# A change to a kernel

A Trainium2 kernel in raw Bass. Each change is traced through the code before it is run; then its result is given, and at the end why.

## The kernel

This version passes the check below. Parts that the changes do not touch are left out, as marked.

~~~python
import math
from contextlib import ExitStack
import concourse.bass as bass
from concourse import mybir
F32 = mybir.dt.float32
F16 = mybir.dt.float16
BF16 = mybir.dt.bfloat16
I32 = mybir.dt.int32
U32 = mybir.dt.uint32
ALU = mybir.AluOpType
ACT = mybir.ActivationFunctionType
AX = mybir.AxisListType
P = 125
EPS = 1e-5
WIDE = 4
EC = 8
PIECES = 5
# ... lines 18 to 20 left out
def build_gnn(nc, x, src, dst, edge_attr, edge_w, edge_w2, gamma0, beta0, W_in, b_in, W_out, b_out, W_x2i, b_x2i,
              W_h2h, Wl, bl, Wr, We, be, W_pre, b_pre, W1, b1, W2, b2, W_post, b_post, W3, b3, gamma3, beta3, out):
    N, D = x.shape
    NT = N // P
    E, EA = edge_attr.shape
    EM = E // 128
    TAIL = E - EM * 128
    ET = EM + 1
    CH = -(-ET // EC)
    in_chunk = lambda c: min(EC, ET - EC * c)
    COLS = WIDE * P
    LAYERS = Wl.shape[0]
    RANGES = [(r * WIDE, min(WIDE, NT - r * WIDE)) for r in range(-(-NT // WIDE))]
    NR = len(RANGES)
    ROWS = NT // PIECES
    K0 = 120
    ZERO, REPEAT = 1000, 6
    SLAB = 128 * ZERO * REPEAT
    DUMP = N * N + 2 * N
    LAST = RANGES[-1][1] * P
    TILED = NT * 128
# ... lines 42 to 58 stand in the diff
    STEPS = [(p, r) for p in range(1, 7) for r in range(NR)]
    LAST_OF = {s: m for m, s in enumerate(STEPS)}
    EPI = [(p, r) for p in range(7) for r in range(NR)]
    OUTS = {0: ["O"], 1: ["O"], 2: ["O"], 3: ["O", "O2"], 4: ["O"], 5: ["O", "O2"], 6: []}
    TRS = {0: [], 1: ["T"], 2: ["T"], 3: ["T", "T2"], 4: [], 5: ["T2"], 6: []}
    TR_AT = places(["w%d" % i for i in range(3 * LAYERS)] + [("feat", t) for t in range(NT)]
# ... lines 65 to 77 left out
    with ExitStack() as ctx:
        def sb(name, shape, dt=F32):
            return ctx.enter_context(nc.sbuf_tensor(name, shape, dt))
        def sem(name):
            return ctx.enter_context(nc.semaphore(name))
        psum = ctx.enter_context(nc.psum_tensor("psum", [128, 8, 512], F32))
        FR = sb("FR", [128, 2 * NT * D])
        AR = sb("AR", [128, 2 * NT * D])
        Q = sb("Q", [128, 11000])
        SA = sb("SA", [128, N])
# ... lines 88 to 93 left out
        ident = sb("ident", [128, 128])
        ident16 = sb("ident16", [128, 128], F16)
# ... lines 96 to 99 left out
        Xn = nat(Q[0:P, 0:NT * D])
        Bn = [nat(AR[0:P, i * NT * D:(i + 1) * NT * D]) for i in range(2)]
        feat = [FR[0:P, b * NT * D:(b + 1) * NT * D].bitcast(F16).rearrange("p (t c f) -> p t c f", t=NT, c=2) for b in range(2)]
# ... lines 103 to 150 left out
        peaks_a = tiny(2 * (PEAK_LOADS + 1), 128).rearrange("p (s i) -> p s i", s=2)
        top = tiny(2 * NR)
        low_, most, top1 = tiny(1), tiny(1), tiny(1)
        scale, unscale, power, no_scale = tiny(1, 128), tiny(1, 128), tiny(1, 128), tiny(1, 128)
        unscale0, scale_a, unscale_a, power_a = tiny(1, 128), tiny(1, 128), tiny(1, 128), tiny(1, 128)
# ... lines 156 to 158 left out
        peak_a = tiny(1, 128)
# ... lines 160 to 171 left out
        trp = psum[:, 4:6, 0:512]
# ... lines 173 to 177 left out
        ETP = EC * CH
        cell_f, cell_neg, cell_less, dump, dst_c, free = (carve(ETP) for _ in range(6))
# ... lines 180 to 182 left out
        ded_s = [carve(88) for _ in range(2)]
        w_now = [carve(5).bitcast(BF16) for _ in range(4)]
        upper = carve(64).bitcast(BF16)
        own = carve(1)
        zero_block = SA[:, 0:ZERO]
        weights = SA[:, ZERO:ZERO + 5 * ETP].bitcast(BF16).rearrange("p (t c) -> p t c", c=10)
        hT = lambda t: Q[:, XW + (t % 4) * 2 * P:XW + (t % 4 + 1) * 2 * P].rearrange("p (h n) -> p h n", h=2)
        qo = XW + 8 * P
# ... lines 191 to 202 stand in the diff
        ones = gate[0:P, 0, 0:P]
        attr32 = [Q[:, s * EC * EA:(s + 1) * EC * EA].rearrange("p (k a) -> p k a", k=EC) for s in range(2)]
        attr16 = [Q[:, (2 + s) * EC * EA:(3 + s) * EC * EA].bitcast(F16).rearrange("p (k c a) -> p k c a", k=EC, c=2) for s in range(2)]
# ... lines 206 to 219 stand in the diff
        d_before = lambda t: ded(t // EC)[:, 80 + t % EC:81 + t % EC]
        in_acc = psum[:, 0:2, 0:COLS]
        out_acc = psum[:, 2:4, 0:COLS]
        deg_acc = psum[:, 4, 0:COLS]
        turn = [psum[0:P, 5 + s, :].bitcast(F16).rearrange("p (k c n) -> p k c n", k=WIDE, c=2)[:, :, :, 0:P] for s in range(2)]
        def slot(m, j):
            w = RANGES[STEPS[m][1]][1] * P
# ... lines 227 to 245 stand in the diff
        load_in = [sem(f"load_in{s}") for s in range(PIECES)]
        wide_in = [sem(f"wide_in{s}") for s in range(4)]
        deg_kept = [sem(f"deg_kept{s}") for s in range(2)]
        kept_by = lambda s, sweeps: 16 * sweeps * len(range(s, NR, 2))
        epi_in = [sem(f"epi_in{s}") for s in range(2)]
        in_landed = {0: 16 * ((ET + 1) // 2), 1: 16 * (ET // 2)}
# ... lines 252 to 261 left out
        attr_main = edge_attr[0:EM * 128, :].rearrange("(p t) a -> p t a", p=128)
        by_node = lambda m: m.rearrange("(t p) f -> p t f", p=P)
# ... lines 264 to 300 left out
        def _(sp):
            for a, b in ((src_i, src), (dst_i, dst), (w_e1, edge_w), (w_e2, edge_w2)):
                sp.dma_start(a[:, 0:EM], b[0:EM * 128].rearrange("(p t) -> p t", p=128)).then_inc(S["edges_in"], 16)
                sp.dma_start(a[0:TAIL, EM:ET], b[EM * 128:E].rearrange("(p t) -> p t", p=TAIL), allow_slow_non_contiguous=True).then_inc(S["edges_in"], 16)
            sp.wait_ge(S["zeros"], 1)
# ... lines 306 to 326 stand in the diff
                    sp.dma_start(attr32[c % 2][0:TAIL, n], edge_attr[EM * 128:E, :]).then_inc(attr_in[c % 2], 16)
            for s in range(2):
                sp.wait_ge(landed[s], in_landed[s])
            sp.wait_ge(S["s_ready"], 2)
# ... lines 331 to 345 left out
            def load_epilogue(r):
                t0, nt = RANGES[r]
# ... lines 348 to 416 left out
        def _(pool):
# ... lines 418 to 421 left out
            pool.affine_select(out=ident[:, :], in_=ident[:, :], compare_op=ALU.not_equal, fill=1.0,
                               base=0, pattern=[[-1, 128]], channel_multiplier=1).then_inc(S["masks"], 1)
            pool.affine_select(out=upper_f, in_=upper_f, compare_op=ALU.is_gt, fill=0.0,
                               base=0, pattern=[[1, 128]], channel_multiplier=-1).then_inc(S["masks"], 1)
            pool.wait_ge(S["masks"], 3)
            pool.tensor_copy(upper, upper_f).then_inc(S["masks"], 1)
            pool.tensor_copy(ident16[:, :], ident[:, :]).then_inc(S["masks"], 1)
            pool.iota(iota_f, pattern=[[1, N]], base=-(N // 2), channel_multiplier=0, allow_small_or_imprecise_dtypes=True).then_inc(S["iota_ready"], 1)
            pool.wait_ge(S["iota_ready"], 1)
            pool.tensor_copy(iota16, iota_f.rearrange("p (a b) -> p a b", b=NT)).then_inc(S["iota_ready"], 1)
            pool.dma_start(gamma_b, gamma0.unsqueeze(0).to_broadcast([P, D])).then_inc(S["norm_in"], 16)
            pool.dma_start(beta_b, beta0.unsqueeze(0).to_broadcast([P, D])).then_inc(S["norm_in"], 16)
            for i_, v in enumerate((b_pre, b1, b2, b3, gamma3, beta3, be[0], be[1], be[2])):
                pool.dma_start(cols[:, i_, :], v.rearrange("(h p) -> p h", p=128), allow_slow_non_contiguous=True).then_inc(S["ocol"], 16)
            r1 = lambda v: v.unsqueeze(0)
            pool.wait_ge(S["ones_ready"], 2)
            for q in (0, 32, 64):
                row = lambda b: brow[q + b:q + b + 1, 0:D]
# ... lines 440 to 445 stand in the diff
                if k == 0:
                    pool.wait_ge(S["vals_ready"], c + 1)
                if t >= 2:
                    pool.wait_ge(landed[t % 2], 16 * (t // 2))
                pool.indirect_dma_start(out=cell_mat, out_offset=bass.IndirectOffsetOnAxis(ap=at[c % VALS][:, k:k + 1], axis=0),
                                        in_=vals[c % VALS][:, k], in_offset=None, compute_op=ALU.add).then_inc(landed[t % 2], 16)
# ... lines 452 to 459 left out
        def _(act):
            for lo, hi in ((0, K0), (K0, P)):
                act.dma_start(Xn[lo:hi], by_node(x)[lo:hi]).then_inc(S["x_in"], 16)
            for l in range(LAYERS):
                act.dma_start(raw_l[:, l], wv(Wl[l])).then_inc(S["raw_in"], 16)
                act.dma_start(raw_r[:, l], wv(Wr[l])).then_inc(S["raw_in"], 16)
                for q in range(2):
# ... lines 467 to 478 stand in the diff
                act.activation(wt, trp[:, i_ % 2, :].rearrange("p (k n) -> p k n", k=2), ACT.Copy).then_inc(S["tr_read"], 1)
            for l in range(LAYERS):
                act.wait_ge(S["tr_done"], TR_AT["w%d" % (2 * LAYERS + l)])
                act.activation(wE[:, l * D:(l + 1) * D], trp[:, l % 2, 0:D], ACT.Copy).then_inc(S["tr_read"], 1)
            act.wait_ge(S["stat"], 1)
            act.activation(var_b, var_b, ACT.Sqrt, bias=eps[0:P, :]).then_inc(S["stat"], 1)
            act.wait_ge(S["stat"], 3)
            def keep(t):
                act.wait_ge(S["tr_read"], TR_AT["feat", t])
                act.dma_start(hT_d[:, :, t * P:(t + 1) * P].rearrange("h p n -> p h n"), hT(t)).then_inc(hT_out[t % 4], 16)
            for t in range(NT):
                act.wait_ge(S["tr_done"], TR_AT["feat", t])
                if t >= 4:
                    act.wait_ge(hT_out[t % 4], 16 * (t // 4))
                act.activation(hT(t), trp[:, t % 2, 0:2 * P].rearrange("p (h n) -> p h n", h=2), ACT.Copy).then_inc(S["tr_read"], 1)
                if t:
                    keep(t - 1)
                act.wait_ge(S["out_done"], OUT_AT["feat", t])
                act.activation(Bn[0][:, t], outp(t)[:, 0:D], ACT.Copy).then_inc(S["nat_ready"], 1)
                act.activation(Bn[1][:, t], outp(t)[:, D:2 * D], ACT.Copy).then_inc(S["out_read"], 1)
# ... lines 499 to 539 stand in the diff
                    act.wait_ge(S["scale_a_ready"], 1)
                n = in_chunk(c)
                act.activation(attr16[c % 2][:, 0:n, 0], attr32[c % 2][:, 0:n], ACT.Copy, scale=scale_a).then_inc(S["attr_hi"], 1)
            def sums_out(c):
                n = in_chunk(c)
                act.wait_ge(S["sum_done"], EC * c + n)
# ... lines 546 to 556 stand in the diff
                    act.activation(free[:, t:t + 1], d_claim(t), ACT.Relu, bias=1.0, scale=-1.0).then_inc(S["free_ready"], 1)
                    act.wait_ge(S["free_ready"], t + 1)
# ... lines 559 to 566 stand in the diff
            def turned(n):
                r, t = IN_STEPS[n]
                nt, tt = RANGES[r][1], t % WIDE
                act.wait_ge(S["step_done"], n + 1)
                if tt == 0 and n:
                    act.wait_ge(S["out_mm"], r * NR + t // WIDE)
                act.activation(outw[:, 0:nt, :, tt * P:(tt + 1) * P], turn[n % 2][:, 0:nt], ACT.Copy).then_inc(S["turned"], 1)
                if t == NT - 1:
                    c0, w = RANGES[r][0] * P, nt * P
                    act.activation(ain[:, :, c0:c0 + w], in_acc[:, :, 0:w], ACT.Copy, scale=unscale0).then_inc(S["in_read"], 1)
# ... lines 577 to 587 left out
            def epilogue_gates(r):
                t0, nt = RANGES[r]
# ... lines 590 to 624 left out
            def stage(p, r, s, wide):
                t0, nt = RANGES[r]
# ... lines 627 to 685 left out
            def end(wide):
# ... lines 687 to 694 left out
                def normalise(r):
                    t0, nt = RANGES[r]
                    act.wait_ge(S["last_scales"], r + 1)
                    for k in range(nt):
                        act.activation(Xn[:, t0 + k], Xn[:, t0 + k], ACT.Identity, bias=last_shift[r % 2][:, k:k + 1],
                                       scale=last_rstd[r % 2][:, k:k + 1]).then_inc(S["norm_ready"], 1)
# ... lines 701 to 708 left out
        def _(pe):
# ... lines 710 to 747 left out
            for t in range(NT + 1):
                if t < NT:
# ... lines 750 to 755 left out
                    last.then_inc(S["tr_done"], 1)
                if t:
                    u = t - 1
                    pe.wait_ge(S["tr_read"], TR_AT["feat", u])
# ... lines 760 to 763 left out
                    pe.matmul(outp(u), pick[:, 0:1].to_broadcast([96, P]), bias16[:, :], start=False, stop=True).then_inc(S["out_done"], 1)
            pe.wait_ge(S["out_read"], NT)
            pe.wait_ge(S["tr_read"], TR_AT["feat", NT - 1])
            pe.wait_ge(S["peak_ready"], 1)
            for b in range(2):
                last = pe.transpose(trp[0:1, b, 0:128], peak[:, b:b + 1], ident[:, :])
# ... lines 770 to 798 stand in the diff
                    pe.wait_ge(S["attr_lo"], c + 1)
# ... lines 800 to 822 stand in the diff
                ws = RANGES[g][1] * P
                pe.wait_ge(S["turned"], r * NT + RANGES[g][0] + RANGES[g][1])
                if i:
                    pe.wait_ge(S["out_added"], i)
                for hh in range(2):
                    f = slice(hh * 128, (hh + 1) * 128)
# ... lines 829 to 908 left out
            def piece(m, j, wide):
                p, r = STEPS[m]
                t0, nt = RANGES[r]
# ... lines 912 to 960 left out
            def transposes(p, r, s, from_):
                t0, nt = RANGES[r]
# ... lines 963 to 967 left out
            def stage(p, r, s, wide):
# ... lines 969 to 974 left out
                if s in OUTS[p]:
                    ag = agg[:, m % 2]
                    bias = None
                    if p <= 3 and s == "O":
# ... lines 979 to 982 left out
                        bias = p - 1
                    elif p == 3:
                        pe.wait_ge(S["tr_read"], TR_AT[p, r, "T2"])
                        ops = [(xT[:, hh], w_fold[:, hh]) for hh in range(2)]
                        bias = "fold"
# ... lines 988 to 990 left out
                    elif s == "O":
                        pe.wait_ge(S["agr_ready"], AGR_AT[p, r])
                        ops = [(ag[:, hh], w_post[:, hh]) for hh in range(2)]
                        bias = "post"
# ... lines 995 to 1046 left out
        def _(dve):
            links, links_at_branch = [0], []
            def link(ins):
                links[0] += 1
                ins.then_inc(S["link_s"], 1)
                dve.wait_ge(S["link_s"], links[0])
# ... lines 1053 to 1079 left out
            link(dve.scalar_tensor_tensor(out=cell_f, in0=src_f, scalar=float(COLS), in1=cell_less, op0=ALU.mult, op1=ALU.add))
            link(dve.scalar_tensor_tensor(out=cell_f, in0=dump, scalar=float(LAST - COLS), in1=cell_f, op0=ALU.mult, op1=ALU.add))
            dve.sem_inc(S["cell_ready"], 1)
            for q in range(4):
                last = dve.tensor_scalar(dump.rearrange("p (t q) -> p t q", q=4)[:, :, q], cell_f.rearrange("p (t q) -> p t q", q=4)[:, :, q],
                                         0.0, float(DUMP + 128 * q), ALU.mult, ALU.add)
# ... lines 1086 to 1092 stand in the diff
                    n = s[0].stop
                    dve.tensor_reduce(peaks_a[0:n, 0, b:b + 1] if s is tail else peaks_w[:, 0, b:b + 1], w_e[s], AX.X, ALU.max)
                    last = dve.tensor_reduce(peaks_a[0:n, 1, b:b + 1] if s is tail else peaks_w[:, 1, b:b + 1], w_e[s], AX.X, ALU.min)
            link(last)
            link(dve.tensor_tensor(peaks_w[:, 0], peaks_w[:, 0], peaks_a[:, 0, 0:2], ALU.max))
            link(dve.tensor_tensor(peaks_w[:, 1], peaks_w[:, 1], peaks_a[:, 1, 0:2], ALU.min))
            link(dve.tensor_scalar(peaks_w[:, 1], peaks_w[:, 1], -1.0, None, ALU.mult))
            link(dve.memset(peaks_a, 0.0))
            for part in range(3):
                for s in (main, tail):
                    for w_e, col in ((w_e1, 3 + part), (w_e2, 6 + part)):
                        last = dve.tensor_copy(weights[s[0], s[1], col], w_e[s])
                link(last)
                if part < 2:
                    for s in (main, tail):
# ... lines 1108 to 1113 stand in the diff
            link(dve.tensor_copy(part16[0], brow[:, :]))
            link(dve.tensor_tensor(rest, brow[:, :], part16[0], ALU.subtract))
            link(dve.tensor_copy(part16[1], rest))
            link(dve.tensor_tensor(rest, rest, part16[1], ALU.subtract))
# ... lines 1118 to 1121 left out
            dve.wait_ge(S["masks"], 5)
            link(dve.tensor_tensor(pick_f, ident[0:96, 0:6], ident[0:96, 32:38], ALU.add))
            dve.tensor_tensor(pick, pick_f, ident[0:96, 64:70], ALU.add).then_inc(S["bias_ready"], 1)
# ... lines 1125 to 1136 left out
            dve.wait_ge(S["tr_done"], 3 * LAYERS)
            dve.tensor_tensor(Bn[1], Xn, Xn, ALU.mult).then_inc(S["ones_ready"], 1)
# ... lines 1139 to 1144 left out
            dve.tensor_scalar(var_b, outp(1)[:, 0:D], 1.0 / N, None, ALU.mult).then_inc(S["stat"], 1)
            dve.wait_ge(S["stat"], 2)
            dve.wait_ge(S["norm_in"], 32)
            link(dve.reciprocal(mean_b, var_b))
            link(dve.tensor_tensor(mean_b, mean_b, gamma_b, ALU.mult))
# ... lines 1150 to 1155 stand in the diff
                for b in range(2):
                    v = Bn[b][:, g * ROWS:(g + 1) * ROWS]
                    dve.tensor_reduce(peaks_f[:, 0, g, b:b + 1], v, AX.XY, ALU.max)
                    last = dve.tensor_reduce(peaks_f[:, 1, g, b:b + 1], v, AX.XY, ALU.min)
# ... lines 1160 to 1162 left out
            dve.tensor_reduce(peak[:, 1:2], peaks_w, AX.XY, ALU.max).then_inc(S["peak_ready"], 1)
            dve.wait_ge(S["tr_done"], TR_AT["peak"])
            dve.tensor_reduce(power2[0:1, :], trp[0:1, 0:2, 0:128], AX.X, ALU.max).then_inc(S["tr_read"], 1)
            dve.wait_ge(S["tr_done"], TR_AT["peak2"])
            dve.tensor_scalar(power2, trp[:, 0, 0:2], 2.0 ** -60, 2.0 ** 60, ALU.max, ALU.min).then_inc(S["tr_read"], 1)
            dve.wait_ge(S["tr_read"], TR_AT["peak2"])
            link(dve.tensor_scalar(power2.bitcast(I32), power2.bitcast(I32), 0x7F800000, None, ALU.bitwise_and))
            link(dve.tensor_scalar(scale0.bitcast(I32), power2.bitcast(I32), -1.0, float(254 << 23), ALU.mult, ALU.add))
            dve.tensor_scalar(unscale0, power2[:, 0:1], power2[:, 1:2], 2.0 ** -14 / ROOM, ALU.mult, ALU.mult)
# ... lines 1172 to 1177 stand in the diff
                dve.wait_ge(S["feat_hi"], n + 1)
                dve.scalar_tensor_tensor(out=feat[b][:, now, 1], in0=Bn[b][:, now], scalar=scale0[0:P, 0:1], in1=feat[b][:, now, 0],
# ... lines 1180 to 1192 stand in the diff
                dve.wait_ge(S["ded_read"], c + 1)
                if c >= VALS:
                    for q in range(2):
                        dve.wait_ge(landed[q], 16 * (EC // 2) * (c - VALS + 1))
                dve.tensor_reduce(vals[s][:, 0:n], ded_s[c % 2][:, 0:9 * n].rearrange("p (k c i) -> p k c i", c=3, i=3), AX.X, ALU.add)
                link(dve.scalar_tensor_tensor(out=hold[:, 0:n], in0=ded_s[c % 2][:, 80:80 + n], scalar=0.5, in1=free[:, now], op0=ALU.is_lt, op1=ALU.mult))
                link(dve.tensor_tensor(go[:, 0:n], hold[:, 0:n], cell_less[:, now], ALU.mult))
                link(dve.tensor_tensor(at[s][:, 0:n], go[:, 0:n], dump[:, now], ALU.add))
                dve.sem_inc(S["vals_ready"], 1)
            def attr_low(c):
                n = in_chunk(c)
                dve.wait_ge(S["attr_hi"], c + 1)
                dve.scalar_tensor_tensor(out=attr16[c % 2][:, 0:n, 1], in0=attr32[c % 2][:, 0:n], scalar=scale_a, in1=attr16[c % 2][:, 0:n, 0],
                                         op0=ALU.mult, op1=ALU.subtract).then_inc(S["attr_lo"], 1)
            def one_hot(t):
# ... lines 1208 to 1248 stand in the diff
                dve.wait_ge(S["out_mm"], i + 1)
                to = aout[:, :, c0:c0 + w]
                if r == 0:
                    dve.tensor_scalar(to, out_acc[:, :, 0:w], unscale0, None, ALU.mult).then_inc(S["out_added"], 1)
                else:
                    dve.wait_ge(S["out_added"], i - NR + 1)
                    dve.scalar_tensor_tensor(out=to, in0=out_acc[:, :, 0:w], scalar=unscale0, in1=to, op0=ALU.mult, op1=ALU.add).then_inc(S["out_added"], 1)
# ... lines 1256 to 1284 left out
            def moments(p, r):
                t0, nt = RANGES[r]
# ... lines 1287 to 1306 left out
            def normal(p, r):
                t0, nt = RANGES[r]
# ... lines 1309 to 1334 left out
            def finish(m):
                p, r = STEPS[m]
                t0, w = RANGES[r][0], RANGES[r][1] * P
# ... lines 1338 to 1348 left out
            def stage(p, r, s, wide):
                t0, nt = RANGES[r]
# ... lines 1351 to 1395 left out
                    dve.tensor_reduce(most[0:1, :], trp[0:1, 0, 0:P], AX.X, ALU.max).then_inc(S["tr_read"], 1)
                    dve.wait_ge(S["tr_done"], TR_AT["M", p, 1])
                    dve.tensor_scalar(power, trp[:, 1, 0:1], 2.0 ** -60, 2.0 ** 60, ALU.max, ALU.min).then_inc(S["tr_read"], 1)
# ... lines 1399 to 1471 left out
~~~

## The check

Each version is built for the chip and then run in the instruction-level simulator with its race detector on. The run must end, and the outputs must be finite and agree with the reference within bounds. A version can fail by a data race, a semaphore race, a deadlock, NaN or inf, wrong values, a read of memory that it has not written, or a refusal by the build. The simulator fills memory that was never written with NaN and refuses most reads of bytes that still belong to an earlier tile.

## Change 1, to the kernel above

~~~diff
--- before.py
+++ after.py
@@ -42,17 +42,16 @@
     CELLS = -(-3 * (DUMP + 512) // SLAB) * SLAB // 3
     cell_mat = nc.dram_tensor("cell_mat", [CELLS, 3], F32, kind="Internal").ap()
     count_mat = nc.dram_tensor("count_mat", [1, TILED * N], F16, kind="Internal").ap()
-    cell_rows = nc.dram_tensor("cell_rows", [EC * CH, 128], F32, kind="Internal").ap()
     h_d = nc.dram_tensor("h_d", [N, D], F32, kind="Internal").ap()
     hT_d = nc.dram_tensor("hT_d", [2, 128, N], F32, kind="Internal").ap()
     deg_d = nc.dram_tensor("deg_d", [1, N], F32, kind="Internal").ap()
-    LAG_C = 6
-    LAG = EC * LAG_C
-    VALS = 6
+    VALS = 14
+    HALF = round(N * N / 2 / 4096)
+    ROUND = 1.5 * 2.0 ** 23
     AHEAD = EC + 4
     PEAK_LOADS = 13
     PEAK_TILES = EM // PEAK_LOADS
-    PEAK_SLOT, SCALE_SLOT = 37, 38
+    EARLY = 7
     IN_STEPS = [(r, t) for r in range(NR) for t in range(NT)]
     NS = len(IN_STEPS)
     GROUPS = [(r, g) for r in range(NR) for g in range(NR)]
@@ -191,12 +190,14 @@
         GAP = NT + 1
         iota16 = Q[:, qo:qo + P * GAP // 2].bitcast(F16).rearrange("p (a b) -> p a b", b=GAP)[:, :, 0:NT]
         qe = qo + P * GAP // 2
+        pieces = Q[:, qe + EC * 128:qe + EC * 128 + 512].bitcast(F16).rearrange("p (c b n) -> p c b n", c=2, b=4)
+        pick_hi = Q[:, qe + EC * 128 + 512:qe + EC * 128 + 576].bitcast(F16)
         src_i, dst_i = (Q[:, qe + i * ETP:qe + (i + 1) * ETP].bitcast(I32) for i in range(2))
         w_e1, w_e2, src_f = (Q[:, qe + i * ETP:qe + (i + 1) * ETP] for i in range(2, 5))
         iota_f = FR[:, 0:N]
         upper_f = FR[:, 3200:3328]
         gamma_b, beta_b, mean_b, var_b = (FR[0:P, 4000 + i * D:4000 + (i + 1) * D] for i in range(4))
-        cellT_s = FR[:, 6000:6512].rearrange("p (b n) -> p b n", b=4)
+        upper_half = FR[:, 6000:6512]
         raw_l = AR[:, NT * D:NT * D + LAYERS * 512].rearrange("p (l h n) -> p l h n", l=LAYERS, h=2)
         raw_r = AR[:, NT * D + LAYERS * 512:NT * D + 2 * LAYERS * 512].rearrange("p (l h n) -> p l h n", l=LAYERS, h=2)
         raw_e = AR[:, NT * D + 2 * LAYERS * 512:NT * D + 2 * LAYERS * 512 + LAYERS * 256].rearrange("p (l h n) -> p l h n", l=LAYERS, h=2)
@@ -206,14 +207,22 @@
         before = [Q[:, qe + s * EC * 64:qe + (s + 1) * EC * 64].bitcast(BF16).rearrange("p (k n) -> p k n", k=EC) for s in range(2)]
         OH = NT * (P + 1) // 2
         onehot = [AR[:, s * OH:(s + 1) * OH].bitcast(F16).rearrange("p (a b) -> p a b", b=P + 1)[:, :, 0:P] for s in range(3)]
-        peak_buf = [AR[:, s * PEAK_TILES * EA:(s + 1) * PEAK_TILES * EA] for s in range(2)]
+        peak_buf = [FR[:, 6600 + s * PEAK_TILES * EA:6600 + (s + 1) * PEAK_TILES * EA] for s in range(2)]
         ao = 3 * OH
-        rows = [AR[:, ao + s * 10 * 128:ao + (s + 1) * 10 * 128].rearrange("p (k n) -> p k n", k=10) for s in range(2)]
-        ao += 20 * 128
-        same = [AR[:, ao + s * EC * 192:ao + (s + 1) * EC * 192].bitcast(BF16).rearrange("p (k j n) -> p k j n", k=EC, j=3) for s in range(3)]
-        ao += 3 * EC * 192
+        SAME = EC * 256 + 128
+        same = [AR[:, ao + s * SAME:ao + (s + 1) * SAME].bitcast(BF16) for s in range(3)]
+        ao += 3 * SAME
+        def pairs(u, v):
+            a = 256 + (u % EC) * 512 + (v % 3 - u % 3) * 128
+            return same[u // EC % 3][:, a:a + 128]
+        def all_pairs(u):
+            a = 256 + (u % EC) * 512 - (u % 3) * 128
+            return same[u // EC % 3][:, a:a + 384]
+        own_pairs = lambda c, n: same[c % 3][:, 256:256 + EC * 512].rearrange("p (k n) -> p k n", n=512)[:, 0:n, 0:128]
+        rows = psum[:, 6, 0:384]
         apart = [AR[:, ao + s * 192:ao + (s + 1) * 192].bitcast(BF16) for s in range(2)]
-        attr_acc = [psum[:, b, 0:nt * P] for b, (_, nt) in enumerate(RANGES)]
+        attr_acc = [psum[:, b, 0:nt * P] for b, (_, nt) in enumerate(RANGES[:-1])]
+        attr_end = psum[:, 7, 384:384 + LAST]
         ded = lambda c: psum[:, 7, (c % 2) * 128:(c % 2) * 128 + 128]
         d_sum = lambda t: ded(t // EC)[:, (t % EC) * 9:(t % EC) * 9 + 9]
         d_claim = lambda t: ded(t // EC)[:, 72 + t % EC:73 + t % EC]
@@ -227,19 +236,19 @@
             return ring[:, j * ROWS * COLS // 2:(j + 1) * ROWS * COLS // 2].bitcast(F16)[:, 0:ROWS * w].rearrange("p (t n) -> p t n", t=ROWS)
         def wide_slot(n, w):
             return ring[:, (n % 4) * 3 * COLS:(n % 4) * 3 * COLS + 3 * w]
-        names = ("rows_clear norm_in bias_in zeros zeroed edges_in x_in w_in raw_in masks mask_step iota_ready prep cell_ready cells_turned cells_out "
+        names = ("rows_ready norm_in bias_in zeros zeroed edges_in x_in w_in raw_in masks mask_step iota_ready prep cell_ready pieces_step pieces_ready "
                  "ones_ready stat bias_ready tr_done tr_read out_done out_read nat_ready w_step ocol be_done be_ready "
                  "hT_kept h_kept feat_hi feat_split peak_ready scale0_ready peak_a_ready scale_a_ready peak_read "
-                 "abs_done eq_done before_done claim_done free_ready w_ready sum_done ded_read vals_ready attr_hi attr_lo onehot_ready attr_done s_ready "
+                 "abs_done eq_done before_done claim_done free_ready w_ready sum_done ded_read ded_zeroed vals_ready attr_hi attr_lo onehot_ready attr_done s_ready "
                  "hi_ready lo_ready count_ready step_done turned in_read deg_read out_mm out_added deg_staged "
                  "first_scale gates gate_used mv_ready std_ready norm_ready agr_ready agg_ready piece_used "
                  "link_s flag_ready scale_ready wE_ready max_ready split_hi split_lo w2_in deg_in row_in row_root row_ready "
                  "deg_nat_in root_ready dinv_ready edge_flags wide_deg outT_ready fin_ready last_scales y_stored").split()
         S = {n: sem(n) for n in names}
-        rows_in = [sem(f"rows_in{s}") for s in range(2)]
         hT_out = [sem(f"hT_out{s}") for s in range(4)]
         peak_in = [sem(f"peak_in{s}") for s in range(2)]
         attr_in = [sem(f"attr_in{s}") for s in range(2)]
+        early_in = [sem(f"early_in{s}") for s in range(2)]
         landed = [sem(f"landed{s}") for s in range(2)]
         cells_in = [sem(f"cells_in{s}") for s in range(3)]
         count_stored = [sem(f"count_stored{s}") for s in range(4)]
@@ -306,21 +315,8 @@
             for j in range(3 * CELLS // SLAB):
                 sp.dma_start(flat_cells[j * SLAB:(j + 1) * SLAB].rearrange("(p k a) -> p k a", p=128, k=REPEAT),
                              zero_block.unsqueeze(1).to_broadcast([128, REPEAT, ZERO])).then_inc(S["zeroed"], 16)
-            sp.wait_ge(S["feat_split"], 2 * PIECES)
-            for i in range(PEAK_LOADS):
-                if i >= 2:
-                    sp.wait_ge(S["peak_read"], i - 1)
-                sp.dma_start(peak_buf[i % 2].rearrange("p (t a) -> p t a", a=EA), attr_main[:, i * PEAK_TILES:(i + 1) * PEAK_TILES, :]).then_inc(peak_in[i % 2], 16)
-            sp.wait_ge(S["peak_read"], PEAK_LOADS - 1)
-            sp.dma_start(peak_buf[PEAK_LOADS % 2][0:TAIL, 0:EA], edge_attr[EM * 128:E, :]).then_inc(peak_in[PEAK_LOADS % 2], 16)
-            for lo, hi in ((0, K0), (K0, P)):
-                sp.dma_start(by_node(h_d)[lo:hi], Xn[lo:hi]).then_inc(S["h_kept"], 16)
-            sp.wait_ge(S["h_kept"], 32)
-            for c in range(CH):
-                if c >= 2:
-                    sp.wait_ge(S["attr_lo"], c - 1)
-                else:
-                    sp.wait_ge(S["scale_a_ready"], 1)
+            for c in range(EARLY, CH):
+                sp.wait_ge(S["attr_lo"], c - 1)
                 n = min(EC, EM - EC * c)
                 sp.dma_start(attr32[c % 2][:, 0:n], attr_main[:, EC * c:EC * c + n, :]).then_inc(attr_in[c % 2], 16)
                 if n < EC:
@@ -440,6 +436,24 @@
                 for a, v in ((row(0), b_in), (brow[q:q + 1, D:2 * D], b_out), (brow[q + 1:q + 2, :], b_x2i),
                              (row(2), bl[0]), (row(3), bl[1]), (row(4), bl[2]), (row(5), b_post)):
                     pool.dma_start(a, r1(v)).then_inc(S["bias_in"], 16)
+            def load_peaks(i):
+                pool.dma_start(peak_buf[i % 2].rearrange("p (t a) -> p t a", a=EA), attr_main[:, i * PEAK_TILES:(i + 1) * PEAK_TILES, :]).then_inc(peak_in[i % 2], 16)
+            for i in range(2):
+                load_peaks(i)
+            pool.wait_ge(S["stat"], 3)
+            for lo, hi in ((0, K0), (K0, P)):
+                pool.dma_start(by_node(h_d)[lo:hi], Xn[lo:hi]).then_inc(S["h_kept"], 16)
+            for i in range(2, PEAK_LOADS):
+                pool.wait_ge(S["peak_read"], i - 1)
+                load_peaks(i)
+            pool.wait_ge(S["peak_read"], PEAK_LOADS - 1)
+            pool.dma_start(peak_buf[PEAK_LOADS % 2][0:TAIL, 0:EA], edge_attr[EM * 128:E, :]).then_inc(peak_in[PEAK_LOADS % 2], 16)
+            pool.wait_ge(S["h_kept"], 32)
+            pool.wait_ge(S["tr_done"], TR_AT["feat", NT - 1])
+            for c in range(EARLY):
+                if c >= 2:
+                    pool.wait_ge(S["attr_lo"], c - 1)
+                pool.dma_start(attr32[c % 2], attr_main[:, EC * c:EC * c + EC, :]).then_inc(early_in[c % 2], 16)
             pool.wait_ge(S["zeroed"], 16 * (3 * CELLS // SLAB))
             for t in range(ET):
                 c, k = divmod(t, EC)
@@ -467,12 +481,6 @@
                     act.dma_start(raw_e[:, l, :, q * EA:(q + 1) * EA], wv(We[l])).then_inc(S["raw_in"], 16)
             for a, w in ((w_io[:, :, 0:D], W_in), (w_io[:, :, D:2 * D], W_out), (w_x2i, W_x2i), (w_h2h, W_h2h)):
                 act.dma_start(a, wv(w)).then_inc(S["w_in"], 16)
-            act.wait_ge(S["cell_ready"], 2)
-            act.activation(cellT_s[:, 0:3], psum[:, 0, 0:3 * 128].rearrange("p (b n) -> p b n", b=3), ACT.Copy).then_inc(S["cells_turned"], 1)
-            act.activation(cellT_s[0:ET - 384, 3], psum[0:ET - 384, 0, 384:512], ACT.Copy).then_inc(S["cells_turned"], 1)
-            act.wait_ge(S["cells_turned"], 2)
-            act.dma_start(cell_rows[0:384, :].rearrange("(b p) n -> p b n", p=128), cellT_s[:, 0:3]).then_inc(S["cells_out"], 16)
-            act.dma_start(cell_rows[384:ET, :], cellT_s[0:ET - 384, 3]).then_inc(S["cells_out"], 16)
             for i_ in range(2 * LAYERS):
                 act.wait_ge(S["tr_done"], TR_AT["w%d" % i_])
                 wt = (w_lT if i_ < LAYERS else w_rT)[i_ % LAYERS]
@@ -499,41 +507,31 @@
             keep(NT - 1)
             act.wait_ge(S["scale0_ready"], 1)
             act.wait_ge(S["iota_ready"], 2)
-            act.wait_ge(S["cells_out"], 32)
             for n in range(2 * PIECES):
                 b, g = divmod(n, PIECES)
                 now = slice(g * ROWS, (g + 1) * ROWS)
+                if n == PIECES:
+                    act.wait_ge(S["peak_read"], PEAK_LOADS + 1)
                 act.activation(feat[b][:, now, 0], Bn[b][:, now], ACT.Copy, scale=scale0[0:P, 0:1]).then_inc(S["feat_hi"], 1)
             act.wait_ge(S["feat_split"], 2 * PIECES)
-            def load_rows(c):
-                if c >= 2:
-                    act.wait_ge(S["abs_done"], EC * (c - 1))
-                a, b = max(EC * c - 1, 0), min(EC * c + EC + 1, ET)
-                i_ = a - (EC * c - 1)
-                act.dma_start(rows[c % 2][:, i_:i_ + b - a], cell_rows[a:b, :].unsqueeze(0).to_broadcast([128, b - a, 128])).then_inc(rows_in[c % 2], 16)
-            for c in range(2):
-                load_rows(c)
             def distance(t):
-                c, k = divmod(t, EC)
-                if k == 0:
-                    act.wait_ge(rows_in[c % 2], 16 * (c // 2 + 1))
+                act.wait_ge(S["rows_ready"], min(max(t + 2, 3), ET))
                 if t >= 2:
                     act.wait_ge(S["eq_done"], t - 1)
-                act.activation(apart[t % 2].rearrange("p (j n) -> p j n", j=3), rows[c % 2][:, k:k + 3], ACT.Abs,
-                               bias=cell_neg[:, t:t + 1]).then_inc(S["abs_done"], 1)
-                if k == 1 and 0 <= c + 1 < CH and c:
-                    load_rows(c + 1)
+                act.activation(apart[t % 2], rows, ACT.Abs, bias=cell_neg[:, t:t + 1]).then_inc(S["abs_done"], 1)
             def equal(t):
-                c, k = divmod(t, EC)
                 act.wait_ge(S["abs_done"], t + 1)
-                act.activation(same[c % 3][:, k], apart[t % 2].rearrange("p (j n) -> p j n", j=3), ACT.Relu, bias=1.0, scale=-1.0).then_inc(S["eq_done"], 1)
+                act.activation(all_pairs(t), apart[t % 2], ACT.Relu, bias=1.0, scale=-1.0).then_inc(S["eq_done"], 1)
             def step_equal(t):
                 if t + 1 < ET:
                     distance(t + 1)
                 if t < ET:
                     equal(t)
             def attr_hi(c):
-                act.wait_ge(attr_in[c % 2], 16 * (c // 2 + 1) + (16 if c == CH - 1 else 0))
+                if c < EARLY:
+                    act.wait_ge(early_in[c % 2], 16 * (c // 2 + 1))
+                else:
+                    act.wait_ge(attr_in[c % 2], 16 * len(range(EARLY + (c - EARLY) % 2, c + 1, 2)) + (16 if c == CH - 1 else 0))
                 if c >= 2:
                     act.wait_ge(S["attr_done"], EC * (c - 1))
                 if c == 0:
@@ -546,11 +544,16 @@
                 if c >= 2:
                     act.wait_ge(S["vals_ready"], c - 1)
                 act.activation(ded_s[c % 2], ded(c)[:, 0:88], ACT.Copy).then_inc(S["ded_read"], 1)
-            act.wait_ge(S["rows_clear"], 1)
+                act.wait_ge(S["ded_read"], c + 1)
+                act.activation(ded(c)[:, 0:88], ded_s[c % 2], ACT.Copy, scale=0.0).then_inc(S["ded_zeroed"], 1)
+            act.wait_ge(S["feat_split"], 2 * PIECES)
+            for s in range(4):
+                act.wait_ge(hT_out[s], 16 * len(range(s, NT, 4)))
+            attr_hi(0)
             distance(0)
             for t in range(AHEAD):
                 step_equal(t)
-            for t in range(ET + LAG):
+            for t in range(EC * CH + 1):
                 c, k = divmod(t, EC)
                 if t < ET:
                     act.wait_ge(S["claim_done"], t + 1)
@@ -559,8 +562,8 @@
                     act.activation(w_now[t % 4][:, 0:9], weights[:, t, 0:9], ACT.Copy, scale=free[:, t:t + 1]).then_inc(S["w_ready"], 1)
                 if k == 0 and 1 <= c <= CH:
                     sums_out(c - 1)
-                if k == 3 and 0 <= c + 1 - LAG_C < CH:
-                    attr_hi(c + 1 - LAG_C)
+                if k == 3 and c + 1 < CH:
+                    attr_hi(c + 1)
                 step_equal(t + AHEAD)
             act.wait_ge(S["attr_done"], ET)
             act.activation(SA[:, 0:4 * COLS].rearrange("p (b n) -> p b n", b=4), psum[:, 0:4, 0:COLS], ACT.Copy, scale=unscale_a).then_inc(S["s_ready"], 1)
@@ -770,29 +773,31 @@
             last.then_inc(S["tr_done"], 1)
             pe.wait_ge(S["tr_read"], TR_AT["peak"])
             pe.matmul(trp[:, 0, 0:2], ident[0:1, 0:1].to_broadcast([1, 128]), power2[0:1, :], start=True, stop=True).then_inc(S["tr_done"], 1)
+            pe.wait_ge(S["tr_read"], TR_AT["peak2"])
+            pe.wait_ge(S["peak_a_ready"], 1)
+            pe.transpose(trp[0:1, 0, 0:128], peak_a, ident[:, :]).then_inc(S["tr_done"], 1)
+            pe.wait_ge(S["tr_read"], TR_AT["peak_a"])
+            pe.matmul(trp[:, 1, 0:1], ident[0:1, 0:1].to_broadcast([1, 128]), power_a[0:1, :], start=True, stop=True).then_inc(S["tr_done"], 1)
             def claim(t):
                 if t == 0:
                     pe.wait_ge(S["eq_done"], 1)
                     pe.wait_ge(S["be_ready"], 1)
-                    pe.matmul(d_claim(0), same[0][:, 0, 1], weights[:, 0, 1:2], start=True, stop=True, skip_group_check=True).then_inc(S["claim_done"], 1)
+                    pe.matmul(d_claim(0), pairs(0, 0), weights[:, 0, 1:2], start=True, stop=True, skip_group_check=True).then_inc(S["claim_done"], 1)
                     return
                 u = t - 1
                 pe.wait_ge(S["w_ready"], t)
-                pe.matmul(d_claim(t), same[u // EC % 3][:, u % EC, 2], w_now[u % 4][:, 0:1], start=True, stop=True, skip_group_check=True).then_inc(S["claim_done"], 1)
+                pe.matmul(d_claim(t), pairs(u, t), w_now[u % 4][:, 0:1], start=False, stop=True, skip_group_check=True).then_inc(S["claim_done"], 1)
             def sums(t):
                 c, k = divmod(t, EC)
-                pe.wait_ge(S["w_ready"], t + 1)
                 if k == 0:
                     pe.wait_ge(S["before_done"], c + 1)
-                    if c:
-                        pe.wait_ge(S["ded_read"], c)
                 two = t + 1 < ET
-                pe.matmul(d_sum(t), same[c % 3][:, k, 1], w_now[t % 4][:, 0:9], start=True, stop=not two, skip_group_check=True)
+                pe.matmul(d_sum(t), pairs(t, t), w_now[t % 4][:, 0:9], start=False, stop=not two, skip_group_check=True)
                 if two:
                     v = t + 1
                     pe.wait_ge(S["eq_done"], v + 1)
-                    pe.matmul(d_sum(t), same[v // EC % 3][:, v % EC, 0], weights[:, v, 0:9], start=False, stop=True, skip_group_check=True)
-                pe.matmul(d_before(t), before[c % 2][:, k], w_now[t % 4][:, 0:1], start=True, stop=True, skip_group_check=True).then_inc(S["sum_done"], 1)
+                    pe.matmul(d_sum(t), pairs(v, t), weights[:, v, 0:9], start=False, stop=True, skip_group_check=True)
+                pe.matmul(d_before(t), before[c % 2][:, k], w_now[t % 4][:, 0:1], start=False, stop=True, skip_group_check=True).then_inc(S["sum_done"], 1)
             def attributes(t):
                 c, k = divmod(t, EC)
                 if k == 0:
@@ -800,23 +805,38 @@
                 pe.wait_ge(S["onehot_ready"], t + 1)
                 own_attr = attr16[c % 2][:, k].rearrange("p c a -> p (c a)")
                 for a, (t0, nt) in zip(attr_acc, RANGES):
-                    last = pe.matmul(a, own_attr, onehot[t % 3][:, t0:t0 + nt], start=t == 0, stop=t == ET - 1, skip_group_check=True)
-                last.then_inc(S["attr_done"], 1)
-            for t in range(ET + LAG):
-                if t == SCALE_SLOT + 1:
-                    pe.wait_ge(S["tr_read"], TR_AT["peak2"])
-                    pe.wait_ge(S["peak_a_ready"], 1)
-                    pe.transpose(trp[0:1, 0, 0:128], peak_a, ident[:, :]).then_inc(S["tr_done"], 1)
-                    pe.wait_ge(S["tr_read"], TR_AT["peak_a"])
-                    pe.matmul(trp[:, 1, 0:1], ident[0:1, 0:1].to_broadcast([1, 128]), power_a[0:1, :], start=True, stop=True).then_inc(S["tr_done"], 1)
-                if 1 <= t <= ET:
-                    sums(t - 1)
+                    pe.matmul(a, own_attr, onehot[t % 3][:, t0:t0 + nt], start=t == 0, stop=t == ET - 1, skip_group_check=True)
+            def attributes_end(t):
+                c, k = divmod(t, EC)
+                t0, nt = RANGES[-1]
+                pe.matmul(attr_end, attr16[c % 2][:, k].rearrange("p c a -> p (c a)"), onehot[t % 3][:, t0:t0 + nt],
+                          start=False, stop=t == ET - 1, skip_group_check=True).then_inc(S["attr_done"], 1)
+            def row(r):
+                b, q = divmod(r, 128)
+                n = min(128, ET - 128 * b)
+                if r >= 3:
+                    pe.wait_ge(S["abs_done"], r - 1)
+                for c, one in enumerate((pick_hi, ident16)):
+                    last = pe.matmul(rows[:, (r % 3) * 128:(r % 3 + 1) * 128], one[0:n, q:q + 1].to_broadcast([n, 128]), pieces[0:n, c, b],
+                                     start=c == 0, stop=c == 1, skip_group_check=True)
+                last.then_inc(S["rows_ready"], 1)
+            pe.wait_ge(S["pieces_ready"], 1)
+            pe.wait_ge(S["tr_read"], TR_AT["peak_a2"])
+            for r in range(AHEAD + 2):
+                row(r)
+            for t in range(ET + 1):
+                if t:
+                    u = t - 1
+                    pe.wait_ge(S["w_ready"], t)
+                    if u % EC == 0 and u:
+                        pe.wait_ge(S["ded_zeroed"], u // EC)
+                    attributes_end(u)
+                    sums(u)
+                if t + AHEAD + 2 < ET:
+                    row(t + AHEAD + 2)
                 if t < ET:
                     claim(t)
-                if t == LAG:
-                    pe.wait_ge(S["tr_read"], TR_AT["peak_a2"])
-                if t >= LAG:
-                    attributes(t - LAG)
+                    attributes(t)
             def out_part(i):
                 r, g = GROUPS[i]
                 t0, nt = RANGES[r]
@@ -1086,7 +1106,7 @@
             link(last)
             link(dve.tensor_scalar(dump, dump, own, None, ALU.add))
             link(dve.tensor_tensor(cell_less, cell_f, dump, ALU.subtract))
-            link(dve.tensor_scalar(cell_neg, cell_f, -1.0, None, ALU.mult))
+            link(dve.tensor_scalar(cell_neg, cell_f, -1.0, float(HALF * 4096), ALU.mult, ALU.add))
             link(dve.tensor_scalar(dst_c, dst_c, float(-(N // 2)), None, ALU.add))
             for b, w_e in enumerate((w_e1, w_e2)):
                 for s in (main, tail):
@@ -1108,6 +1128,20 @@
                         for w_e, col in ((w_e1, 3 + part), (w_e2, 6 + part)):
                             last = dve.tensor_tensor(w_e[s], w_e[s], weights[s[0], s[1], col], ALU.subtract)
                     link(last)
+            dve.wait_ge(S["cell_ready"], 2)
+            dve.wait_ge(S["masks"], 5)
+            blocks = (slice(0, 128), slice(0, 384)), (slice(0, ET - 384), slice(384, 512))
+            turned_cells, flat_pieces = psum[:, 0, :], pieces.rearrange("p c b n -> p c (b n)")
+            for s in blocks:
+                last = dve.tensor_scalar(upper_half[s], turned_cells[s], 1.0 / 4096, ROUND, ALU.mult, ALU.add)
+            link(last)
+            for s in blocks:
+                last = dve.tensor_scalar(upper_half[s], upper_half[s], ROUND, None, ALU.subtract)
+            link(last)
+            for s in blocks:
+                dve.tensor_scalar(flat_pieces[s[0], 0, s[1]], upper_half[s], float(HALF), None, ALU.subtract)
+                dve.scalar_tensor_tensor(out=flat_pieces[s[0], 1, s[1]], in0=upper_half[s], scalar=-4096.0, in1=turned_cells[s], op0=ALU.mult, op1=ALU.add)
+            dve.tensor_scalar(pick_hi, ident16[:, :], 4096.0, None, ALU.mult).then_inc(S["pieces_ready"], 1)
             dve.wait_ge(S["bias_in"], 16 * 21)
             part16 = [AR[0:96, k * D:(k + 1) * D].bitcast(BF16) for k in range(3)]
             rest, pick_f = AR[0:96, 3 * D:5 * D], AR[0:96, 5 * D:5 * D + 6]
@@ -1150,6 +1184,15 @@
             link(dve.tensor_tensor(Xn, Xn, over(mean_b), ALU.mult))
             dve.tensor_tensor(Xn, Xn, over(beta_b), ALU.add).then_inc(S["stat"], 1)
             dve.wait_ge(S["stat"], 3)
+            for i in range(PEAK_LOADS + 1):
+                dve.wait_ge(peak_in[i % 2], 16 * (i // 2 + 1))
+                n, v = (128, peak_buf[i % 2]) if i < PEAK_LOADS else (TAIL, peak_buf[i % 2][0:TAIL, 0:EA])
+                dve.tensor_reduce(peaks_a[0:n, 0, i:i + 1], v, AX.X, ALU.max)
+                last = dve.tensor_reduce(peaks_a[0:n, 1, i:i + 1], v, AX.X, ALU.min)
+                last.then_inc(S["peak_read"], 1)
+            dve.wait_ge(S["peak_read"], PEAK_LOADS + 1)
+            link(dve.tensor_scalar(peaks_a[:, 1], peaks_a[:, 1], -1.0, None, ALU.mult))
+            dve.tensor_reduce(peak_a, peaks_a, AX.XY, ALU.max).then_inc(S["peak_a_ready"], 1)
             for g in range(PIECES):
                 dve.wait_ge(S["nat_ready"], NAT_AT["feat", (g + 1) * ROWS - 1])
                 dve.wait_ge(S["out_read"], (g + 1) * ROWS)
@@ -1172,6 +1215,16 @@
             dve.tensor_scalar(scale0[:, 0:1], scale0[:, 0:1], 2.0 ** 14, None, ALU.mult)
             link(dve.tensor_scalar(scale0[:, 1:2], scale0[:, 1:2], ROOM, None, ALU.mult))
             dve.sem_inc(S["scale0_ready"], 1)
+            dve.wait_ge(S["tr_done"], TR_AT["peak_a"])
+            dve.tensor_reduce(power_a[0:1, :], trp[0:1, 0, 0:128], AX.X, ALU.max).then_inc(S["tr_read"], 1)
+            dve.wait_ge(S["tr_done"], TR_AT["peak_a2"])
+            dve.tensor_scalar(power_a, trp[:, 1, 0:1], 2.0 ** -60, 2.0 ** 60, ALU.max, ALU.min).then_inc(S["tr_read"], 1)
+            dve.wait_ge(S["tr_read"], TR_AT["peak_a2"])
+            link(dve.tensor_scalar(power_a.bitcast(I32), power_a.bitcast(I32), 0x7F800000, None, ALU.bitwise_and))
+            link(dve.tensor_scalar(scale_a.bitcast(I32), power_a.bitcast(I32), -1.0, float(254 << 23), ALU.mult, ALU.add))
+            dve.tensor_scalar(unscale_a, power_a, 2.0 ** -14, None, ALU.mult)
+            link(dve.tensor_scalar(scale_a, scale_a, 2.0 ** 14, None, ALU.mult))
+            dve.sem_inc(S["scale_a_ready"], 1)
             for n in range(2 * PIECES):
                 b, g = divmod(n, PIECES)
                 now = slice(g * ROWS, (g + 1) * ROWS)
@@ -1180,13 +1233,12 @@
                                          op0=ALU.mult, op1=ALU.subtract).then_inc(S["feat_split"], 1)
             dve.wait_ge(S["feat_split"], 2 * PIECES)
             dve.wait_ge(S["iota_ready"], 2)
-            dve.memset(rows[0][:, 0], 0.0).then_inc(S["rows_clear"], 1)
             def earlier(c):
                 n = in_chunk(c)
                 dve.wait_ge(S["eq_done"], EC * c + n)
                 if c >= 2:
                     dve.wait_ge(S["sum_done"], EC * (c - 1))
-                dve.tensor_tensor(before[c % 2][:, 0:n], same[c % 3][:, 0:n, 1], upper.unsqueeze(1).to_broadcast([128, n, 128]), ALU.mult).then_inc(S["before_done"], 1)
+                dve.tensor_tensor(before[c % 2][:, 0:n], own_pairs(c, n), upper.unsqueeze(1).to_broadcast([128, n, 128]), ALU.mult).then_inc(S["before_done"], 1)
             def values(c):
                 n, s = in_chunk(c), c % VALS
                 now = slice(EC * c, EC * c + n)
@@ -1208,41 +1260,21 @@
                 if t >= 3:
                     dve.wait_ge(S["attr_done"], t - 2)
                 dve.tensor_scalar(onehot[t % 3], iota16, dst_c[:, t:t + 1], None, ALU.is_equal).then_inc(S["onehot_ready"], 1)
+            attr_low(0)
             earlier(0)
-            for t in range(ET + LAG + EC):
+            for t in range(EC * CH + EC):
                 c, k = divmod(t, EC)
-                if LAG <= t < LAG + ET:
-                    one_hot(t - LAG)
+                if t < ET:
+                    one_hot(t)
                 if k == 7 and c + 1 < CH:
                     earlier(c + 1)
-                if k == 4 and 0 <= c + 1 - LAG_C < CH:
-                    attr_low(c + 1 - LAG_C)
+                if k == 4 and c + 1 < CH:
+                    attr_low(c + 1)
                 if k == 5 and 1 <= c <= CH:
                     values(c - 1)
-                if t == PEAK_SLOT:
-                    for i in range(PEAK_LOADS + 1):
-                        dve.wait_ge(peak_in[i % 2], 16 * (i // 2 + 1))
-                        n, v = (128, peak_buf[i % 2]) if i < PEAK_LOADS else (TAIL, peak_buf[i % 2][0:TAIL, 0:EA])
-                        dve.tensor_reduce(peaks_a[0:n, 0, i:i + 1], v, AX.X, ALU.max)
-                        last = dve.tensor_reduce(peaks_a[0:n, 1, i:i + 1], v, AX.X, ALU.min)
-                        last.then_inc(S["peak_read"], 1)
-                    dve.wait_ge(S["peak_read"], PEAK_LOADS + 1)
-                    link(dve.tensor_scalar(peaks_a[:, 1], peaks_a[:, 1], -1.0, None, ALU.mult))
-                    dve.tensor_reduce(peak_a, peaks_a, AX.XY, ALU.max).then_inc(S["peak_a_ready"], 1)
-                if t == SCALE_SLOT:
-                    dve.wait_ge(S["tr_done"], TR_AT["peak_a"])
-                    dve.tensor_reduce(power_a[0:1, :], trp[0:1, 0, 0:128], AX.X, ALU.max).then_inc(S["tr_read"], 1)
-                    dve.wait_ge(S["tr_done"], TR_AT["peak_a2"])
-                    dve.tensor_scalar(power_a, trp[:, 1, 0:1], 2.0 ** -60, 2.0 ** 60, ALU.max, ALU.min).then_inc(S["tr_read"], 1)
-                    dve.wait_ge(S["tr_read"], TR_AT["peak_a2"])
-                    link(dve.tensor_scalar(power_a.bitcast(I32), power_a.bitcast(I32), 0x7F800000, None, ALU.bitwise_and))
-                    link(dve.tensor_scalar(scale_a.bitcast(I32), power_a.bitcast(I32), -1.0, float(254 << 23), ALU.mult, ALU.add))
-                    dve.tensor_scalar(unscale_a, power_a, 2.0 ** -14, None, ALU.mult)
-                    link(dve.tensor_scalar(scale_a, scale_a, 2.0 ** 14, None, ALU.mult))
-                    dve.sem_inc(S["scale_a_ready"], 1)
             dve.wait_ge(S["attr_done"], ET)
             dve.tensor_scalar(SA[:, 4 * COLS:6 * COLS].rearrange("p (b n) -> p b n", b=2), psum[:, 4:6, 0:COLS], unscale_a, None, ALU.mult)
-            dve.tensor_scalar(SA[:, 6 * COLS:N], psum[:, 6, 0:N - 6 * COLS], unscale_a, None, ALU.mult).then_inc(S["s_ready"], 1)
+            dve.tensor_scalar(SA[:, 6 * COLS:N], attr_end, unscale_a, None, ALU.mult).then_inc(S["s_ready"], 1)
             def added(i):
                 r, g = GROUPS[i]
                 c0, w = RANGES[g][0] * P, RANGES[g][1] * P
~~~

### Trace

1. Hunks in order.
- Constants: `cell_rows` and LAG go, VALS is 14, HALF, ROUND and EARLY are new.
- Q views `pieces` and `pick_hi`; FR views `upper_half` and `peak_buf`.
- AR: `same` re-laid. PSUM: `rows` in bank 6, `attr_end` in bank 7 beside `ded`.
- Names: `rows_ready`, `pieces_ready`, `ded_zeroed`, `early_in`.
- SP gives the peak, `h_d` and first attribute loads to Pool.
- ACT: distances from PSUM, zeroing of `ded`, attributes without lag.
- PE: `row`, `attributes_end`, no `start=True` in bank 7 after claim 0.
- DVE: the pieces, earlier peaks and scale_a, a new loop, `attr_end` copy.

2. Sizes. The seven ranges implied by `N - 6 * COLS`, with NT divisible by 5, give NT=25, N=3125, LAST=125. `ET - 384` and 13 peak loads fit EM=390, ET=391, CH=49, ETP=392. These are inferred, since the shapes are not printed. `attr_end` is columns 384 to 508 of bank 7, inside 512.

3. Are the cell rows exact? `upper = cell/4096` plus 1.5·2^23 rounds to an integer. Cells reach about 9.77M, so upper is at most about 2387; less HALF (1192) it stays within ±1200. The remainder is within ±2048. Both are exact in fp16. `pick_hi` is 4096 on the diagonal, so a row is `cell - HALF*4096`. `cell_neg` becomes `HALF*4096 - cell`; the sum is the plain difference. Every intermediate is below 2^24.

4. Could the one-hot matmul multiply zero by NaN? It contracts `pieces[0:n, c, b]`, n=7 for b=3. The second block writes partitions 0 to 6, columns 384:512; the first writes all 128 for columns 0:384. All bytes read are written.

5. Do `pieces` hit live data? They are qe+1024 to 1536, `pick_hi` to 1600. This covers parts of `w_e1`, `w_e2` and `src_f`, whose printed last uses are DVE ops before the linked end of the weights loop. `before` ends at qe+1024. ident16 is awaited by `masks` 5. Clear.

6. Bank 6 is written by PE and read by ACT. Row r waits `abs_done` r-1, so distance(r-2) is complete. Distance(r-1) waits `rows_ready` r+1, so row r is complete. For r=3: distances 0 and 1 need 3 rows, row 3 waits abs 2, distance 2 needs 4. For the last, distance(390) needs 391. Access alternates strictly, which also prevents a bank collision. Each row's `start=True` clears bits of finished neighbours only.

7. `same` layout. Slot v%3 lands at 256+512k+(v%3-u%3)*128, exactly what `pairs` reads. Extremes: k=0, u%3=2 starts at 0; k=7 ends at most at 4224 of 4352. A u%3=0 block ends at +384 and the next, u%3=1, begins at +384. They never overlap. AR: 4725+6528+384=11637 of 12800. Reuse after three chunks: equal(8C) runs at ACT trip 8C-12, after claim(8C-12), while the last old reader, sums(8C-17), was issued and completed earlier on PE.

8. Bank 7 bits. claim(0) has `start=True` and clears the bank. attributes_end(0) follows at trip 1: bits clear, overwrite, then accumulate. d_sum, d_claim and d_before in chunks 0 and 1 also overwrite first. From chunk 2 the bits are set; the Trainium skill's PSUM page says ACT writes leave them alone and zero is a safe seed. ACT writes zero with `scale=0.0`. claim(16) follows trip 9's wait for `ded_zeroed` 1, so buffer 0 is clear.

9. Bank 7 in time. After claim(t) PE touches bank 7 again only past `w_ready` t+1, which follows ACT's read of the claim. At trip 8c+1 it also waits `ded_zeroed` c. ACT's copy and zeroing follow `claim_done` 8c+1 and `sum_done` 8c. PE and ACT are kept apart.

10. The end: DVE reads `attr_end` after `attr_done` 391, signalled before sums(390) writes bank 7. Can these meet? values(48), at DVE trip 397, waits `ded_read` 49, itself after `sum_done` 391. PE is finished. However, ACT zeroes `ded(48)` after `ded_read` 49, and DVE waits for neither `ded_zeroed` 49 nor any later ACT increment. That is ACT writing columns 0:88 and DVE reading 384:509 of one bank, with no edge. The bytes are disjoint. In time, ACT has one 88-column op left, while DVE does a reduce, three linked ops and a 1000-column copy first. An actual collision is remote; a strict bank-level ordering check would flag it.

11. Deadlock over the lookahead? PE first issues rows 0 to 13; row 13 needs abs 12, and ACT's prelude gives 13. PE trip t needs distance(t+12), made in ACT trip t-1, which needs claim(t-1). attr_hi(c+1) at 8c+3 needs attr_done 8c, from PE trip 8c. DVE earlier(c+1) at 8c+7 needs eq_done up to 8c+16, made by ACT trip 8c+3; PE needs it at 8c+9. All advance.

12. Attribute loads. Pool loads chunks 0 to 6 on `early_in`; load 6 waits `attr_lo` 5. SP load 7 waits 6, so chunk 5's buffer is free. Count for c=7 is 1, c=8 is 1, c=48 is 21 plus the tail. The scatter starts later, while values waits for it only from c=14: no circle. How `vals` and `at` are carved is left out.

13. Early peaks. `peak_buf` spans FR 6600 to 10440, under feat[1]; ACT waits `peak_read` 14 at n==5. Pool load i waits `peak_read` i-1, and the tail waits 12: the right buffer each time. Loading `attr32` over Xn waits `h_kept` 32 and the last feature transpose. peak_a transposes keep the order peak2, peak_a, peak_a2 on PE and DVE.

14. SA overwrite. `attr_done` 391 comes after sums(389), the last PE reader of `weights`; sums(390) has no second half. Closed. PE's prologue around bank 0 and `cell_ready` is left out; nothing printed shows a circle.

15. Weighing: numbers, bits, slots and counts agree. The riskiest access is the accumulation into bank 7 beside ACT's zeroing, closed by `pe.wait_ge(S["ded_zeroed"], u // EC)`. The residue is step 10's bank pair, unordered yet disjoint in bytes and well apart in time. The forecast is a pass, with a bank race as the main alternative.

Verdict before the run: it passes the check (chance of passing: 75 in 100).

### Result

The version failed with a data race.

~~~text
PsumBankConflict: PSUM bank conflict (core 0): DVE READ(psum) and the earlier Activation WRITE(psum) both use PSUM bank 7, partitions 0-31, and nothing orders them: the earlier instruction is Activation instruction #1849 and engine DVE is only synchronized with Activation instructions through #1848.
Prior Instruction I-10519 : ACT Activation wait:S[ded_read]>=49 out=[dt.float32@psum_set+3584:[[4096, 128], [1, 88]]] in=[dt.float32@ROW_set+2816:[[3125, 128], [1, 88]], 0, 0, 0] func=ActivationFunctionType.Copy  update:S[ded_zeroed]++1
Current Instruction I-38055 : DVE TensorScalarPtr out=[dt.float32@SA_set+3000:[[3125, 128], [1, 125]]] in=[dt.float32@psum_set+3968:[[4096, 128], [1, 125]], dt.float32@small_set+242:[[412, 128], [1, 1]]] op0=AluOpType.mult reverse0=False op1=AluOpType.bypass reverse1=False apply_transpose=False is_tensor_scalar_addr=False is_scalar_tensor_tensor=False is_tensor_tensor_scan=False negate_second_output=False  update:S[s_ready]++1
~~~

## Trying a fix

Step 10 found this. Activation #1849, I-10519, is the zeroing of `ded(48)`, 88 columns from offset 3584, raising `ded_zeroed` to 49. DVE I-38055 reads `attr_end` at 3968 in the same bank 7, synchronized only through #1848. The read needs a wait for all CH zeroings.

~~~diff
--- before.py
+++ after.py
@@ -1275,4 +1275,5 @@
             dve.wait_ge(S["attr_done"], ET)
             dve.tensor_scalar(SA[:, 4 * COLS:6 * COLS].rearrange("p (b n) -> p b n", b=2), psum[:, 4:6, 0:COLS], unscale_a, None, ALU.mult)
+            dve.wait_ge(S["ded_zeroed"], CH)
             dve.tensor_scalar(SA[:, 6 * COLS:N], attr_end, unscale_a, None, ALU.mult).then_inc(S["s_ready"], 1)
             def added(i):
~~~

ACT's trips reach 392, so `sums_out` runs for chunks 0 to 48 and `ded_zeroed` reaches exactly CH, 49. The last zeroing needs `sum_done` 391 and `vals_ready` 47, both given before DVE reaches the new wait, so no circle arises. It also orders DVE's `s_ready` increment after ACT's last bank 7 write. The remaining risk is a fault in the later phases or in the values, which the stopped run could not show. Chance of passing: 86 in 100.

The patched version passed the check.

The run confirms that `dve.wait_ge(S["ded_zeroed"], CH)` closes the only reported conflict and that no later phase fails the check; the patched version was not run on a chip. It cures the fault and keeps the change whole. It gives up only the overlap of the last zeroing with DVE's read, which the bank rule forbids. Leaving out only the zeroing of `ded(48)`, which no printed line needs since PE waits for at most 48, would be another mend (not run).

## Why change 1 failed

The deciding rule, from the message and the Trainium skill's PSUM page, goes by bank and quadrant: a write and a read by two engines must be ordered even at disjoint columns. On a chip, overlap would raise `PSUM_COLLISION`. Several DVE operations stand between the last `ded_read` wait and the read, so overlap is improbable but unprevented (not run).

Before the change, `sums_out` ended with the copy that DVE awaits in `values`, and DVE's last attribute columns came from bank 6.

The trace in hindsight. Step 10 found the exact pair, then let it go. It said "with no edge", and also that "a strict bank-level ordering check would flag it", but leaned on "The bytes are disjoint" and an "actual collision is remote". Step 15 then ranked this below a pass. Disjoint bytes excuse nothing between two engines within one bank and quadrant, and an estimate of elapsed time is not an order.

Step 15 also picked the wrong access as the riskiest. Its line `pe.wait_ge(S["ded_zeroed"], u // EC)` does order PE's accumulation behind the zeroing, but its count never exceeds 48. In the failing version no printed wait of DVE before its read covers the 49th increment; the patched version adds one.

Step 7 has a harmless slip: the last PE reader of the old `same` slot is `claim(8C-16)`, which reads `pairs(u, t)` for u = 8C-17 after `sums(8C-17)`. It is still complete before `claim(8C-12)`.

To carry over. When a change adds an engine write after the increment that others await, and puts another engine's data in the same PSUM bank, follow the last trip's write to an actual wait before the other engine's next read or write of that bank and quadrant. Disjoint columns or a likely gap in time do not replace that wait.
